# A change to a kernel

A Trainium2 kernel in raw Bass. Each change is traced through the code before it is run; then its result is given, and at the end why.

## The inputs

The reference program's inputs, by name, type and shape:

~~~text
x: float32 [50000, 256]
src: int32 [25000]
dst: int32 [25000]
edge_weight: float32 [25000]
L0_gnn_W: float32 [256, 256]
L1_gnn_W1: float32 [256, 1024]
L1_gnn_b1: float32 [1024]
L1_gnn_gamma: float32 [1024]
L1_gnn_beta: float32 [1024]
L1_gnn_W2: float32 [1024, 256]
L1_gnn_b2: float32 [256]
~~~

## The kernel

This version passes the check below. Parts that the changes do not touch are left out, as marked.

~~~python
def gnn_program(nc, x, src, dst, edge_weight, W, W1, b1, gamma, beta, W2, b2, out):
    from contextlib import ExitStack
    import concourse.bass as bass
    from concourse import mybir
    F32, F32R, I32 = mybir.dt.float32, mybir.dt.float32r, mybir.dt.int32
    ALU = mybir.AluOpType
    ACT = mybir.ActivationFunctionType
    P = 128
    N, D = x.shape
    E = src.shape[0]
    HID = W1.shape[1]
    KB = D // P
    MB = HID // P
# ... lines 14 to 23 left out
    AHEAD = 4
# ... lines 25 to 27 left out
    ROWS = 4
    CHUNK = P * ROWS
    FULL_CHUNKS = N // CHUNK
    TAIL_NODES = N - FULL_CHUNKS * CHUNK
    TAIL_ROWS = 3
    TAIL_P = TAIL_NODES // TAIL_ROWS
    assert TAIL_P * TAIL_ROWS == TAIL_NODES and TAIL_P <= P and TAIL_P % 16 == 0
    CHUNKS = FULL_CHUNKS + 1
# ... lines 36 to 49 left out
    with ExitStack() as ctx:
        def sb(name, shape, dt=F32):
            return ctx.enter_context(nc.sbuf_tensor(name, shape, dt))
        def sem(name):
            return ctx.enter_context(nc.semaphore(name))
# ... lines 55 to 59 left out
        before = sb("before", [P, P])
# ... lines 61 to 75 left out
        norm_now = [sb(f"norm_now{s}", [P, 2, ROWS]) for s in range(2)]
# ... lines 77 to 87 left out
        def carve(arena, start, *shape):
            size = 1
            for n in shape:
                size *= n
            names = "abcd"[:len(shape)]
            flat = arena[:, start:start + size]
            tile = flat.rearrange(f"p ({' '.join(names)}) -> p {' '.join(names)}", **dict(zip(names, shape))) if len(shape) > 1 else flat
            return tile, start + size
        SLOT = QUAD * D
        LOADS = 4
# ... lines 98 to 104 left out
        BOTH_LAYERS = (RING[1] + 5) * SLOT + 2 * QUAD * QUAD * P + 2 * QUAD * P
# ... lines 106 to 116 left out
        rows_lo = [carve(edge_rows, (2 + s) * SLOT, QUAD, D)[0] for s in range(2)]
        summed_hi, summed_lo = (carve(edge_rows, 4 * SLOT + s * KB * QUAD * P, KB, QUAD * P)[0] for s in range(2))
        SQUARE = 32
        BANDS = P // SQUARE
        CB = D // SQUARE
        HALF = CHUNK // 2
        PAIRS = MB // 2
# ... lines 124 to 126 left out
        HT_SIZE = H_PARTS * HALF
        late_r = sb("late_r", [P, 4 * HT_SIZE + 8 * CHUNK], F32R)
        hT_hi = [carve(late_r, s * HT_SIZE, HT_SIZE)[0] for s in range(2)]
        hT_lo = [carve(late_r, (2 + s) * HT_SIZE, HT_SIZE)[0] for s in range(2)]
        hid_hi = [carve(late_r, 4 * HT_SIZE + m * CHUNK, CHUNK)[0] for m in range(4)]
        hid_lo = [carve(late_r, 4 * HT_SIZE + (4 + m) * CHUNK, CHUNK)[0] for m in range(4)]
        gram_in = [carve(late_r, s * ROWS * 2 * D, ROWS, 2, D)[0] for s in range(2)]
        late = sb("late", [P, BOTH_LAYERS - (4 * HT_SIZE + 8 * CHUNK)])
        agg_in = [carve(late, s * SLOT, ROWS, D)[0] for s in range(LOADS)]
# ... lines 136 to 142 stand in the diff
        x1_rows = sb("x1_rows", [P, LOADS * SLOT])
        x1_in = [carve(x1_rows, s * SLOT, ROWS, D)[0] for s in range(LOADS)]
        x1_out = x1_in[2:4]
        w1_f = sb("w1_f", [P, KB, HID])[:, :, :]
        w2_f = sb("w2_f", [P, MB, D])[:, :, :]
        w1_cov = w2_f.rearrange("p m d -> p (m d)").rearrange("p (k n) -> p k n", k=KB)
        w1_mixed = w2_f.rearrange("p m d -> p (m d)").rearrange("p (f g n) -> p f g n", f=4, g=PAIRS)
        w1_hi = sb("w1_hi", [P, WEIGHT_PARTS, PAIRS, P], F32R)[:, :, :, :]
        w1_lo = sb("w1_lo", [P, WEIGHT_PARTS, PAIRS, P], F32R)[:, :, :, :]
        w2_hl = sb("w2_hl", [P, MB, 2, D], F32R)[:, :, :, :]
        node_std = sb("node_std", [P, CHUNKS, ROWS])
        node_rstd = sb("node_rstd", [P, CHUNKS, ROWS])
        node_shift = sb("node_shift", [P, CHUNKS, ROWS])
        hid_rows = sb("hid_rows", [P, 2 * CHUNK])
        hid = [carve(hid_rows, s * CHUNK, CHUNK)[0] for s in range(2)]
        gram_sum, mu_row, cov0, cov1 = (carve(hid_rows, s * D, D)[0] for s in range(4))
        cov = [cov0, cov1]
        h_rows = sb("h_rows", [P, 2 * SLOT])
# ... lines 161 to 180 left out
        pool_gate = sem("pool_gate")
        class Layer:
            def __init__(self, n):
# ... lines 184 to 191 left out
                self.gathered = [sem(f"gathered_L{n}_{s}") for s in range(RING[n])]
# ... lines 193 to 209 left out
                self.scattered = [sem(f"scattered_L{n}_{s}") for s in range(2)]
                self.retired = sem(f"retired_L{n}")
        layers = [Layer(0), Layer(1)]
        stats_loaded = [sem(f"stats_loaded{s}") for s in range(2)]
        stats_taken = sem("stats_taken")
        stats_done = sem("stats_done")
        node_std_ready = sem("node_std_ready")
        gram_x_loaded = [sem(f"gram_x_loaded{s}") for s in range(LOADS)]
# ... lines 218 to 223 stand in the diff
        gram_used = sem("gram_used")
        bn_pe = sem("bn_pe")
        bn_act = sem("bn_act")
        bn_ready = sem("bn_ready")
        w12_split = sem("w12_split")
# ... lines 229 to 232 left out
        turned_ready = sem("turned_ready")
        hT_stored = sem("hT_stored")
        hT_loaded = sem("hT_loaded")
        t1_ready = sem("t1_ready")
        t2_ready = sem("t2_ready")
# ... lines 238 to 244 stand in the diff
        u3_read = sem("u3_read")
        up_ready = sem("up_ready")
        up_done = sem("up_done")
        hid_ready = sem("hid_ready")
        hid_hi_ready = sem("hid_hi_ready")
        hid_lo_ready = sem("hid_lo_ready")
# ... lines 251 to 257 left out
        class Turn:
# ... lines 259 to 265 left out
            def slot(self, slots):
                assert self.per % slots == 0
                return self.base % slots
            def use(self, slots):
                return self.i * (self.per // slots) + self.base // slots if self.per else self.base // slots
# ... lines 271 to 274 left out
        def turns(eng, total, head, tail, step, loop=None, per=AHEAD):
            for t in range(head):
                step(Turn(0, 0, t))
            passes = (total - head - tail) // per
            def body(i):
                for u in range(per):
                    step(Turn(i, per, head + u))
            if loop:
                loop(passes, body)
            else:
                with eng.Fori(0, passes) as i:
                    body(i)
            for t in range(head + passes * per, total):
                step(Turn(0, 0, t))
        assert LOADS == 4
        MAIN_PASSES = (CHUNKS - 1 - 3) // LOADS
        def shape_of(n):
            return (TAIL_P, TAIL_ROWS) if isinstance(n, int) and n == CHUNKS - 1 else (P, ROWS)
        def has(n, ahead):
            return not isinstance(n, int) or n + ahead < CHUNKS
        def is_first(n):
            return isinstance(n, int) and n == 0
        def following(n, s, k):
            return n + 1, (s + 1) % LOADS, (k if s < LOADS - 1 else k + 1)
        def width(n):
            return shape_of(n)[1] * P
        def turn_of(s, k):
            return 2 * k + s // 2
        def after_next(n, s, k):
            return following(*following(n, s, k))
        def quarters(i):
            pair = ps_a[:, 2 * (i % 2):2 * (i % 2) + 2, :].rearrange("p t (v x) -> p (t v) x", v=2)
            return pair
        def band_rows(table, n):
            if isinstance(n, int) and n == CHUNKS - 1:
                start, whole = FULL_CHUNKS * CHUNK, TAIL_P // SQUARE
# ... lines 311 to 324 left out
        def main_schedule(eng, step, loop=None):
# ... lines 326 to 336 left out
        def chunk_schedule(eng, step, single=2):
# ... lines 338 to 350 left out
        def _(sp):
            sp.sem_inc(out_retired, 2)
            def pieces(table):
                return table[0:N, :].rearrange("n d -> (n d)").rearrange("(i a e) -> i a e", i=COPY_PIECES, a=COPY_PARTS)
            def copy_piece(i):
                if i >= 2:
                    sp.wait_ge(x1_copied[i % 2], 16 * (i // 2))
                sp.dma_start(pieces(x1_table)[i], pieces(x)[i]).then_inc(x1_copied[i % 2], 16)
# ... lines 359 to 385 left out
            def load_stats(c, s, k):
                sp.wait_ge(stats_taken, c + 1)
                sp.dma_start(tile_of(x1_in[s], c), chunk_of(x1_table, c)).then_inc(stats_loaded[s], 16)
            chunk_schedule(sp, load_stats)
            sp.wait_ge(stats_taken, CHUNKS + 2)
            def load_gram_x(t):
                s = t.slot(LOADS)
                sp.dma_start(tile_of(x1_in[s], t.n), chunk_of(x1_table, t.n)).then_inc(gram_x_loaded[s], 16)
            def load_gram_agg(t):
                s = t.slot(LOADS)
                sp.dma_start(tile_of(agg_in[s], t.n), chunk_of(agg_table, t.n)).then_inc(gram_a_loaded[s], 16)
            def load_gram(t):
                if t.n_above(LOADS - 1):
                    sp.wait_ge(gram_h, t.n + 1)
# ... lines 400 to 405 left out
            sp.wait_ge(gram_h, CHUNKS + LOADS)
            def load_main(n, s):
                sp.dma_start(tile_of(x1_in[s % 2], n), chunk_of(x1_table, n)).then_inc(main_loaded[s % 2], 16)
                sp.dma_start(tile_of(agg_in[s % 2], n), chunk_of(agg_table, n)).then_inc(main_loaded[s % 2], 16)
# ... lines 410 to 412 left out
            def turn_h(n):
# ... lines 414 to 419 left out
                sp.wait_ge(hT_stored, 16 * BANDS * n + 16 * BANDS)
                sp.dma_start(hT_f[:, 0:KB * width(n)].rearrange("p (k t) -> p k t", k=KB),
                             hT_table[:, 0:width(n)].rearrange("(k p) t -> p k t", p=P)).then_inc(hT_loaded, 16)
            def store(n, s, k):
# ... lines 424 to 434 left out
                sp.sem_inc(out_retired, 1)
# ... lines 436 to 455 left out
        def _(pool):
# ... lines 457 to 473 left out
            for l in layers:
                pool.sem_inc(l.retired, AHEAD)
            def gather(l, op):
                g, a = op // QUAD, op % QUAD
                if a == 0 and g >= l.ring:
                    pool.wait_ge(l.normed_ready, g - l.ring + 1)
                    pool.sem_inc(pool_gate, 1)
# ... lines 481 to 496 left out
            for l in layers:
# ... lines 498 to 508 left out
                pool.sem_inc(pool_gate, 1)
                for t in range(GROUPS):
# ... lines 511 to 516 left out
                    pool.sem_inc(l.retired, 1)
            def add_agg(n, s, k):
# ... lines 519 to 524 left out
                pool.tensor_tensor(by_square[0:p, 0:j, :, :],
                                   relu_ln[0][0:p, 0:j, :].rearrange("p j (c e) -> p j c e", e=SQUARE),
                                   agg_in[s % 2][0:p, 0:j, :].rearrange("p j (c e) -> p j c e", e=SQUARE), ALU.add).then_inc(h_ready, 1)
            def mix_h(n):
                half = width(n) // 2
                b12, b11, b22, b21 = (hT_f[:, q * half:(q + 1) * half] for q in range(4))
                t1, t2, t3, t4 = (t_f[:, q * half:(q + 1) * half] for q in range(4))
                pool.wait_ge(hT_loaded, 16 * n + 16)
                if not is_first(n):
                    pool.wait_ge(hT_lo_ready, 2 * n)
                pool.tensor_tensor(t1, b12, b11, ALU.subtract).then_inc(t1_ready, 1)
                pool.tensor_tensor(t3, b22, b12, ALU.subtract)
                pool.wait_ge(t1_ready, n + 1)
                pool.tensor_tensor(t2, b22, t1, ALU.subtract).then_inc(t2_ready, 1)
                pool.wait_ge(t2_ready, n + 1)
                pool.tensor_tensor(t4, b21, t2, ALU.subtract).then_inc(t_ready, 1)
            def main(n, s, k):
                if has(n, 1):
                    mix_h(n + 1)
                if has(n, 3):
                    pick_norm(n + 3, (s + 1) % 2)
                if has(n, 2):
                    add_agg(*after_next(n, s, k))
# ... lines 548 to 553 stand in the diff
            pick_norm(2, 0)
            add_agg(1, 1, 0)
            mix_h(0)
            main_schedule(pool, main)
        @block.scalar
        def _(act):
            def load_edges(tile, ids, loaded):
                for p0, p1, cols in ((0, EVEN_ROWS, COLS), (EVEN_ROWS, FULL_EDGE_ROWS, COLS), (FULL_EDGE_ROWS, P, LAST_EDGES)):
                    act.dma_start(tile[p0:p1, 0:cols], ids[p0 * COLS:p0 * COLS + (p1 - p0) * cols].rearrange(
# ... lines 563 to 573 left out
            act.activation(wT_hi[:, :, :].rearrange("p k o -> p (k o)"), ps_a[:, 0, 0:KB * D], ACT.Copy).then_inc(wT_ready, 1)
            for l in layers:
                act.sem_inc(l.message_ready, 2)
                act.sem_inc(l.targets_ready, 1)
            act.wait_ge(consts_ready, 2)
            def take_targets(l, t):
# ... lines 580 to 582 left out
                act.activation(targets_sb[s], ps_a[:, 0, :], ACT.Copy).then_inc(l.targets_ready, 1)
# ... lines 584 to 598 left out
            def weigh(l, t):
                s = t.slot(2)
                act.wait_ge(l.normed_ready, t.n + 1)
                for a in range(QUAD):
                    act.activation(rows_hi[s][:, a, :], normed[s][:, a, :], ACT.Copy,
                                   scale=info_now[t.slot(AHEAD)][:, QUAD + a:QUAD + a + 1]).then_inc(l.rows_hi_ready, 1)
            def take_sums(l, t):
                for kb in range(KB):
                    act.wait_ge(l.summed, t.n * KB + kb + 1)
                    act.activation(summed_hi[:, kb, :], ps_a[:, 2 + kb, :], ACT.Copy).then_inc(l.sums_hi_ready, 1)
            def take_message(l, t):
# ... lines 610 to 612 left out
                act.activation(message[s].rearrange("p (u a) d -> p u (a d)", u=2), ps_b[:, 2 * s:2 * s + 2, :],
                               ACT.Copy).then_inc(l.message_ready, 1)
# ... lines 615 to 627 left out
            for l in layers:
# ... lines 629 to 631 left out
                    for t in range(GROUPS + 1):
                        edges(l, Turn(0, 0, t))
                else:
                    turns(act, GROUPS + 1, 1, 3, lambda t: edges(l, t), per=l.ring)
            act.wait_ge(stats_done, CHUNKS)
# ... lines 637 to 643 stand in the diff
            def gram_norm(t):
                s = t.slot(LOADS)
                act.wait_ge(norm_picked, t.n + 1)
                act.wait_ge(gram_x_loaded[s], t.use(LOADS) * 16 + 16)
                act.wait_ge(gram_h, t.n + LOADS - 1)
                relu_norm(t.n, t.slot(2), s).then_inc(gram_relu, 1)
            def gram(t):
                s = t.slot(2)
                if (t + 1).below(CHUNKS):
                    gram_norm(t + 1)
                act.wait_ge(gram_h, t.n + LOADS + 1)
                act.wait_ge(gram_used, t.n + 1)
                p, j = shape_of(t.n)
                act.activation(gram_in[s][0:p, 0:j, 0, :], h[s][0:p, 0:j, :], ACT.Copy).then_inc(gram_hi, 1)
            gram_norm(Turn(0, 0, 0))
            turns(act, CHUNKS, 0, 4, gram)
            def prepare(n, s, k, half):
                p, j = shape_of(n)
                if half == 0:
                    act.wait_ge(norm_picked, CHUNKS + n + 1)
                    act.wait_ge(main_loaded[s % 2], 32 * turn_of(s, k) + 32)
                    if not is_first(n):
                        act.wait_ge(h_ready, n)
                for r in halves(j)[half]:
                    ins = act.activation(relu_ln[0][0:p, r, :], x1_in[s % 2][0:p, r, :], ACT.Relu,
                                         scale=norm_now[s % 2][0:p, 0, r:r + 1], bias=norm_now[s % 2][0:p, 1, r:r + 1])
                if half == 1:
                    ins.then_inc(ln_ready, 1)
            act.wait_ge(gram_used, CHUNKS + 2)
            act.activation(gram0[:, :], ps_a[:, 0, :], ACT.Copy)
            act.activation(gram1[:, :], ps_a[:, 1, 0:D + P], ACT.Copy).then_inc(bn_act, 1)
            def take_hT(n, s):
                half = width(n) // 2
                act.wait_ge(hT_loaded, 16 * n + 16)
                act.activation(hT_hi[s % 2][:, 0:T1 * half], hT_f[:, half:4 * half], ACT.Copy).then_inc(hT_hi_ready, 1)
            def take_mixed(n, s):
                half = width(n) // 2
                act.wait_ge(t_ready, n + 1)
                act.activation(hT_hi[s % 2][:, T1 * half:H_PARTS * half], t_f[:, 0:4 * half], ACT.Copy).then_inc(hT_hi_ready, 1)
            prepare(0, 0, 0, 0)
            prepare(0, 0, 0, 1)
            prepare(1, 1, 0, 0)
            prepare(1, 1, 0, 1)
            take_hT(0, 0)
            take_mixed(0, 0)
            act.wait_ge(bn_pe, 3 + KB)
            act.activation(bn_std[:, :], ps_b[:, 1, 0:MB], ACT.Sqrt, bias=eps_col[:, :]).then_inc(bn_act, 1)
            def relu_hidden(n, m):
                w = width(n)
                i, lower = m // 2, m % 2
                act.wait_ge(up_done, MB * n + m + 1)
                if not lower:
                    act.wait_ge(u3_read, PAIRS * n + i + 1)
                if m >= 2 or not is_first(n):
                    act.wait_ge(hid_lo_ready, MB * n + m - 1)
# ... lines 699 to 730 stand in the diff
                def __init__(self):
                    self.before, self.n = 0, 0
                def then(self, ins):
                    self.n += 1
                    ins.then_inc(dve_step, 1)
                    return self.n
                def wait(self, number=None):
                    dve.wait_ge(dve_step, self.before + (self.n if number is None else number))
            chain = Chain()
            def looped(count, per, body):
                start = chain.before + chain.n
                with dve.Fori(0, count) as i:
                    chain.before, chain.n = i * per + start, 0
                    body(i)
                    assert chain.n == per, chain.n
                chain.before, chain.n = start + count * per, 0
            dve.wait_ge(ids_blank, 3)
            dve.wait_ge(info_loaded, 3 * LOAD_PARTS)
            for n in range(2):
# ... lines 750 to 754 left out
                dve.tensor_tensor(edge_info[n][:, :, 2 * QUAD:3 * QUAD], edge_info[n][:, :, 2 * QUAD:3 * QUAD],
                                  edge_info[n][:, :, 0:QUAD], ALU.subtract).then_inc(info_built, 1)
# ... lines 757 to 762 left out
            def row_statistics(l, t):
                dve.wait_ge(l.gathered[t.slot(l.ring)], (t.use(l.ring) + 1) * (16 * QUAD))
# ... lines 765 to 767 left out
            def row_aggregates(l, t, number):
                chain.wait(number)
# ... lines 770 to 779 left out
            def row_shift(l, t, number):
                s = t.slot(2)
                chain.wait(number)
                dve.scalar_tensor_tensor(row_norm[s][:, 1, :], row_moments[s][:, :, 0], -1.0, row_norm[s][:, 0, :],
                                         ALU.mult, ALU.mult).then_inc(l.norm_ready, 1)
# ... lines 785 to 793 left out
            def compare_before(l, t):
                s = t.slot(2)
                dve.wait_ge(l.same_ready, t.n + 3)
                dve.tensor_tensor(same_before[s], same_diagonal[s].bitcast(F32),
                                  before[:, :].rearrange("p (a q) -> p a q", a=1).to_broadcast([P, QUAD, P]),
                                  ALU.mult).then_inc(l.before_ready, 1)
# ... lines 800 to 806 left out
            def sums_low(l, t, kb):
                dve.wait_ge(l.sums_hi_ready, t.n * KB + kb + 1)
                dve.tensor_tensor(summed_lo[:, kb, :], ps_a[:, 2 + kb, :], summed_hi[:, kb, :].bitcast(F32),
                                  ALU.subtract).then_inc(l.sums_lo_ready, 1)
# ... lines 811 to 814 left out
            def scatter_rows(l, t, number):
                chain.wait(number)
                dve.wait_ge(l.retired, t.n + 1)
                dve.tensor_tensor(scatter_now[t.slot(AHEAD)][:, :], shift[:, :], info_now[t.slot(AHEAD)][:, 0:QUAD],
                                  ALU.add).then_inc(l.scatter_ready, 1)
# ... lines 820 to 825 left out
            def node_aggregates(c, s, number):
                p, j = shape_of(c)
                chain.wait(number)
                dve.sem_inc(stats_taken, 1)
# ... lines 830 to 832 left out
            def keep_aggregates(c, s, number):
                p, j = shape_of(c)
                chain.wait(number)
# ... lines 836 to 876 left out
            dve.sem_inc(stats_taken, 2)
            dve.sem_inc(gram_h, LOADS)
            for l in layers:
                dve.sem_inc(l.same_ready, 2)
                dve.sem_inc(l.scatter_ready, 2)
            dve.sem_inc(gram_lo, 2)
# ... lines 883 to 885 left out
            dve.tensor_tensor(wT_lo[:, :, :].rearrange("p k o -> p (k o)"), ps_a[:, 0, 0:KB * D],
                              wT_hi[:, :, :].rearrange("p k o -> p (k o)").bitcast(F32), ALU.subtract).then_inc(wT_ready, 1)
            EDGE = 3
            NODE = 4
            for l in layers:
# ... lines 891 to 897 left out
                SPLIT_AT = 8
                first = (1, SPLIT_AT)[l.n]
# ... lines 900 to 925 left out
                def edge_pass(i):
                    for u in range(l.ring):
                        edge_step(l, Turn(i, l.ring, first + u))
                if passes:
                    looped(passes, l.ring * (EDGE + NODE * l.n), edge_pass)
                for t in range(first + passes * l.ring, GROUPS):
# ... lines 932 to 935 left out
            chain.then(dve.scalar_tensor_tensor(node_shift[:, :, :], node_moments[:, :, :, 0], -1.0, node_rstd[:, :, :],
                                                ALU.mult, ALU.mult))
            chain.wait()
            def pick_norm(c, s):
                dve.tensor_copy(norm_now[s][:, 0, :], node_rstd[:, bass.ds(c, 1), :].rearrange("p c j -> p (c j)"))
                dve.tensor_copy(norm_now[s][:, 1, :], node_shift[:, bass.ds(c, 1), :].rearrange("p c j -> p (c j)")).then_inc(norm_picked, 1)
            pick_norm(0, 0)
            pick_norm(1, 1)
# ... lines 944 to 953 stand in the diff
                s, p, j = t.slot(2), *shape_of(t.n)
                if (t + 1).below(CHUNKS):
                    gram_add(t + 1)
                dve.wait_ge(gram_hi, t.n + 1)
                dve.tensor_tensor(gram_in[s][0:p, 0:j, 1, :], h[s][0:p, 0:j, :], gram_in[s][0:p, 0:j, 0, :].bitcast(F32),
                                  ALU.subtract).then_inc(gram_lo, 1)
            gram_add(Turn(0, 0, 0))
            turns(dve, CHUNKS, 0, 4, gram)
            pick_norm(0, 0)
            pick_norm(1, 1)
            def hT_low(n, s, mixed):
                half = width(n) // 2
# ... lines 966 to 973 stand in the diff
                    dve.wait_ge(hT_stored, 16 * BANDS * n)
                dve.transpose(h_turned, h[0].rearrange("p j d -> p (j d)")).then_inc(turned_ready, 1)
            dve.wait_ge(gram_used, CHUNKS + 2)
            chain.then(dve.tensor_scalar(gram_sum[:, :], ps_a[:, 2, 0:D], 1.0 / N, None, ALU.mult))
            chain.wait()
            dve.scalar_tensor_tensor(mu_row[:, :], ps_a[:, 2, D:2 * D], 1.0 / N, gram_sum[:, :], ALU.mult,
                                     ALU.add).then_inc(bn_act, 1)
            dve.wait_ge(bn_act, 2)
            chain.then(dve.tensor_tensor(cov[0][:, :], gram0[:, 0:D], gram0[:, D:2 * D], ALU.add))
            chain.then(dve.tensor_tensor(cov[1][:, P:D], gram1[:, 0:P], gram1[:, D:D + P], ALU.add))
            dve.wait_ge(bn_pe, 1)
            chain.wait()
            chain.then(dve.tensor_tensor(cov[0][:, :], cov[0][:, :], ps_b[:, 0, 0:D], ALU.add))
            chain.then(dve.tensor_tensor(cov[1][:, P:D], cov[1][:, P:D], ps_b[:, 0, D:D + P], ALU.add))
            chain.then(dve.tensor_scalar(mu_col[:, :], ps_b[:, 3, 0:KB], 1.0 / P, None, ALU.mult))
            chain.wait()
            chain.then(dve.scalar_tensor_tensor(cov[0][:, :], cov[0][:, :], 1.0 / N, ps_b[:, 1, 0:D], ALU.mult, ALU.subtract))
            dve.scalar_tensor_tensor(cov[1][:, P:D], cov[1][:, P:D], 1.0 / N, ps_b[:, 2, P:D], ALU.mult,
                                     ALU.subtract).then_inc(bn_act, 1)
# ... lines 993 to 995 left out
            for i in range(KB):
                dve.wait_ge(bn_pe, 3 + i)
                dve.tensor_tensor(w1_cov[:, i, :].rearrange("p (a n) -> p a n", a=2),
                                  w1_f[:, i, :].rearrange("p (a n) -> p a n", a=2),
                                  ps_a[:, 2 * i:2 * i + 2, :], ALU.mult).then_inc(bn_act, 1)
            dve.wait_ge(bn_act, 4 + KB)
            dve.tensor_tensor(w1_cov[:, 0, :], w1_cov[:, 0, :], w1_cov[:, 1, :], ALU.add).then_inc(bn_act, 1)
            hT_low(0, 0, False)
            hT_low(0, 0, True)
            dve.wait_ge(bn_pe, 3 + KB)
            chain.then(dve.tensor_tensor(bn_mean[:, :], ps_b[:, 2, 0:MB], b1_v, ALU.add))
# ... lines 1007 to 1009 left out
            chain.then(dve.tensor_tensor(bn_scale[:, :], bn_scale[:, :], gamma_v, ALU.mult))
            chain.then(dve.tensor_tensor(bn_mean[:, :], b1_v, bn_mean[:, :], ALU.subtract))
            chain.wait()
            chain.then(dve.tensor_tensor(bn_bias[:, :], bn_scale[:, :], bn_mean[:, :], ALU.mult))
            chain.wait()
            dve.tensor_tensor(bn_bias[:, :], bn_bias[:, :], beta_v, ALU.add).then_inc(bn_ready, 1)
            def add_p5_to_u2(n, i):
# ... lines 1017 to 1034 stand in the diff
                if half == 0:
                    dve.wait_ge(out_retired, n + 1)
                    dve.wait_ge(down_half, n + 1)
                else:
                    dve.wait_ge(down_done, MB * n + MB)
                chain.then(dve.tensor_tensor(out_sb[s % 2][0:p, bands, :], ps_b[0:p, bands, 0:D],
                                             b2_bc[0:p, :].rearrange("p (a d) -> p a d", a=1).to_broadcast([p, 2, D]), ALU.add))
                chain.wait()
                dve.tensor_tensor(out_sb[s % 2][0:p, bands, :], out_sb[s % 2][0:p, bands, :], ps_b[0:p, bands, D:2 * D],
                                  ALU.add).then_inc(down_read, 1)
            def finish(n, s, k):
                p = width(n) // BANDS
                dve.wait_ge(down_read, 2 * n + 2)
                dve.wait_ge(x1_out_loaded[s % 2], 16 * ROWS * turn_of(s, k) + moved_rows(n))
                dve.scalar_tensor_tensor(out_sb[s % 2][0:p, :, :], out_sb[s % 2][0:p, :, :], 0.0, x1_out[s % 2][0:p, :, :],
                                         ALU.max, ALU.add).then_inc(out_ready, 1)
# ... lines 1051 to 1077 stand in the diff
            hidden_low(CHUNKS - 1, MB - 1)
            read_down(*end[0:2], 0)
            read_down(*end[0:2], 1)
            finish(*end)
        @block.tensor
        def _(pe):
            for l in layers:
                pe.sem_inc(l.message_done, 2)
                pe.sem_inc(l.counted, 2)
            pe.sem_inc(gram_used, 2)
# ... lines 1088 to 1158 left out
            def gram(t):
                s, p, j = t.slot(2), *shape_of(t.n)
                pe.wait_ge(gram_lo, t.n + 3)
                for r in range(j):
                    first = not t.per and t.n == 0 and r == 0
                    last = not t.per and t.n == CHUNKS - 1 and r == j - 1
# ... lines 1165 to 1188 left out
            for m in range(MB):
# ... lines 1190 to 1192 left out
            def product(n, s, i, number):
                weight, part, to, first = {1: (A11, B11, 0, True), 2: (A12, B21, 0, False), 3: (S4, B22, 3, False),
                                           4: (A22, T4, 2, False), 5: (S1, T1, 1, True), 6: (S2, T2, 2, False),
                                           7: (S3, T3, 2, False)}[number]
                half = width(n) // 2
                cols = slice(part * half, (part + 1) * half)
                terms = ((w1_hi, hT_hi), (w1_hi, hT_lo), (w1_lo, hT_hi))
                for t, (w_part, h_part) in enumerate(terms):
                    ins = pe.matmul(quarters(i)[:, to, 0:half], w_part[:, weight, i, :], h_part[s % 2][:, cols],
                                    start=(first and t == 0), stop=(t == len(terms) - 1), skip_group_check=True)
                return ins
            def p5(n, s, i):
                if i == 0:
                    pe.wait_ge(hT_lo_ready, 2 * n + 2)
                if i >= 2 or not is_first(n):
# ... lines 1208 to 1214 stand in the diff
                product(n, s, i, 2)
            def p7_p3(n, s, i):
                pe.wait_ge(u2_read, PAIRS * n + i + 1)
                product(n, s, i, 7)
                product(n, s, i, 3).then_inc(up_done, 1)
            def p4(n, s, i):
                pe.wait_ge(hid_ready, MB * n + 2 * i + 1)
                product(n, s, i, 4).then_inc(up_done, 1)
            def down(n, m, a):
                p = width(n) // BANDS
                if a == 0:
                    pe.wait_ge(hid_hi_ready, MB * n + m + 1)
                    pe.wait_ge(hid_lo_ready, MB * n + m + 1)
                if m == 0 and a % 2 == 0 and not is_first(n):
                    pe.wait_ge(down_read, 2 * n - 1 + a // 2)
                w2 = w2_hl[:, m, :, :].rearrange("p t d -> p (t d)")
                at = (a if m % 2 else (a + 2) % BANDS) * p
                pe.matmul(ps_b[0:p, a, :], hid_hi[m % 4][:, at:at + p], w2, start=(m == 0), stop=(m == MB - 1), skip_group_check=True)
                ins = pe.matmul(ps_b[0:p, a, 0:D], hid_lo[m % 4][:, at:at + p], w2[:, 0:D], start=False, stop=(m == MB - 1),
                                skip_group_check=True)
                if a == BANDS - 1:
# ... lines 1236 to 1250 stand in the diff
                    ins = pe.matmul(ps_b[:, 1, m:m + 1], w1_cov[:, 0, m * P:(m + 1) * P], ones[:, 0:1], start=True, stop=True)
                ins.then_inc(bn_pe, 1)
            column_sums()
            pe.wait_ge(w12_split, 1)
            for t in (1, 3):
# ... lines 1256 to 1265 stand in the diff
                        elif step == "1":
                            p1(n, s, i)
                        elif step == "62":
                            p6_p2(n, s, i)
                        elif step == "73":
                            p7_p3(n, s, i)
                        elif step == "4":
                            if i > 0:
                                p4(n, s, i - 1)
# ... lines 1275 to 1290 stand in the diff
    from concourse import mybir
    from concourse.bass_utils import run_bass_kernel_spmd
    nc = bacc.Bacc("TRN2", target_bir_lowering=False, num_devices=1)
    given = dict(x=x, src=src, dst=dst, edge_weight=edge_weight, W=L0_gnn_W, W1=L1_gnn_W1, b1=L1_gnn_b1,
                 gamma=L1_gnn_gamma, beta=L1_gnn_beta, W2=L1_gnn_W2, b2=L1_gnn_b2)
# ... lines 1296 to 1303 left out
~~~

## The check

Each version is built for the chip and then run in the instruction-level simulator with its race detector on. The run must end, and the outputs must be finite and agree with the reference within bounds. A version can fail by a data race, a semaphore race, a deadlock, NaN or inf, wrong values, a read of memory that it has not written, or a refusal by the build. The simulator fills memory that was never written with NaN and refuses most reads of bytes that still belong to an earlier tile.

## Change 1, to the kernel above

~~~diff
--- before.py
+++ after.py
@@ -136,7 +136,7 @@
         t_f = carve(late, 2 * SLOT, 4 * HALF)[0]
         hT_f = carve(late, 3 * SLOT, KB * CHUNK)[0]
         relu_ln = [carve(late, (4 + s) * SLOT, ROWS, D)[0] for s in range(2)]
-        p5_sb = carve(late, 5 * SLOT, HALF)[0]
+        p5_sb = [carve(late, 5 * SLOT + s * HALF, HALF)[0] for s in range(2)]
         gram0, at = carve(late, 6 * SLOT, 2 * D)
         gram1, at = carve(late, at, D + P)
         assert at <= BOTH_LAYERS - (4 * HT_SIZE + 8 * CHUNK)
@@ -218,6 +218,7 @@
         gram_a_loaded = [sem(f"gram_a_loaded{s}") for s in range(LOADS)]
         norm_picked = sem("norm_picked")
         gram_relu = sem("gram_relu")
+        gram_last_row = sem("gram_last_row")
         gram_h = sem("gram_h")
         gram_hi = sem("gram_hi")
         gram_lo = sem("gram_lo")
@@ -238,7 +239,7 @@
         t_ready = sem("t_ready")
         hT_hi_ready = sem("hT_hi_ready")
         hT_lo_ready = sem("hT_lo_ready")
-        p1_done = sem("p1_done")
+        p1_p5_done = sem("p1_p5_done")
         p1_p5_taken = sem("p1_p5_taken")
         p6_done = sem("p6_done")
         u2_read = sem("u2_read")
@@ -548,6 +549,16 @@
             def pick_norm(c, s):
                 pool.tensor_copy(norm_now[s][:, 0, :], node_rstd[:, bass.ds(c, 1), :].rearrange("p c j -> p (c j)"))
                 pool.tensor_copy(norm_now[s][:, 1, :], node_shift[:, bass.ds(c, 1), :].rearrange("p c j -> p (c j)")).then_inc(norm_picked, 1)
+            def gram_norm(t):
+                s, (p, j) = t.slot(2), shape_of(t.n)
+                r = j - 1
+                pool.wait_ge(norm_picked, t.n + 1)
+                pool.wait_ge(gram_x_loaded[t.slot(LOADS)], t.use(LOADS) * 16 + 16)
+                pool.wait_ge(gram_h, t.n + LOADS - 1)
+                pool.sem_inc(pool_gate, 1)
+                pool.tensor_scalar(relu_ln[s][0:p, r, :], x1_in[t.slot(LOADS)][0:p, r, :], norm_now[s][0:p, 0, r:r + 1],
+                                   norm_now[s][0:p, 1, r:r + 1], ALU.mult, ALU.add).then_inc(gram_last_row, 1)
+            turns(pool, CHUNKS, 0, 4, gram_norm)
             pool.wait_ge(gram_used, CHUNKS + 2)
             add_agg(0, 0, 0)
             pool.wait_ge(norm_picked, CHUNKS + 2)
@@ -637,7 +648,7 @@
             act.activation(node_std[:, :, :], node_moments[:, :, :, 1], ACT.Sqrt, bias=eps_col[:, :]).then_inc(node_std_ready, 1)
             def relu_norm(c, s, load):
                 p, j = shape_of(c)
-                for r in range(j):
+                for r in range(j - 1):
                     ins = act.activation(relu_ln[s][0:p, r, :], x1_in[load][0:p, r, :], ACT.Relu,
                                          scale=norm_now[s][0:p, 0, r:r + 1], bias=norm_now[s][0:p, 1, r:r + 1])
                 return ins
@@ -699,32 +710,55 @@
                 from_ps = quarters(i)[:, 1:3, 0:w // 2] if lower else quarters(i)[:, 0:4:3, 0:w // 2]
                 act.activation(hid[m % 2][:, 0:w].rearrange("p (v x) -> p v x", v=2), from_ps, ACT.Relu,
                                scale=bn_scale[:, m:m + 1], bias=bn_bias[:, m:m + 1]).then_inc(hid_ready, 1)
+            def hidden_high(n, m):
+                w = width(n)
                 if m >= 4 or not is_first(n):
                     act.wait_ge(down_done, MB * n + m - 3)
                 act.wait_ge(hid_ready, MB * n + m + 1)
                 act.activation(hid_hi[m % 4][:, 0:w], hid[m % 2][:, 0:w], ACT.Copy).then_inc(hid_hi_ready, 1)
             def take_p1_p5(n, i):
                 half = width(n) // 2
-                act.wait_ge(p1_done, PAIRS * n + i + 1)
+                act.wait_ge(p1_p5_done, PAIRS * n + i + 1)
                 act.activation(quarters(i)[:, 2, 0:half], quarters(i)[:, 0, 0:half], ACT.Copy)
-                act.activation(p5_sb[:, 0:half], quarters(i)[:, 1, 0:half], ACT.Copy).then_inc(p1_p5_taken, 1)
+                act.activation(p5_sb[i % 2][:, 0:half], quarters(i)[:, 1, 0:half], ACT.Copy).then_inc(p1_p5_taken, 1)
             def main(n, s, k):
-                for i in range(PAIRS):
-                    take_p1_p5(n, i)
-                    if i == 3 and has(n, 1):
-                        take_mixed(n + 1, s + 1)
-                    if i > 0:
-                        relu_hidden(n, 2 * i - 1)
-                    elif not is_first(n):
-                        relu_hidden(n - 1, MB - 1)
-                    if i < 2 and has(n, 2):
-                        prepare(*after_next(n, s, k), i)
-                    if i == 2 and has(n, 1):
-                        take_hT(n + 1, s + 1)
-                    relu_hidden(n, 2 * i)
+                first = is_first(n)
+                if not first:
+                    relu_hidden(n - 1, 6)
+                take_p1_p5(n, 0)
+                if not first:
+                    hidden_high(n - 1, 6)
+                    relu_hidden(n - 1, 7)
+                if has(n, 2):
+                    prepare(*after_next(n, s, k), 0)
+                if not first:
+                    hidden_high(n - 1, 7)
+                take_p1_p5(n, 1)
+                relu_hidden(n, 0)
+                hidden_high(n, 0)
+                relu_hidden(n, 1)
+                hidden_high(n, 1)
+                relu_hidden(n, 2)
+                take_p1_p5(n, 2)
+                hidden_high(n, 2)
+                relu_hidden(n, 3)
+                hidden_high(n, 3)
+                if has(n, 2):
+                    prepare(*after_next(n, s, k), 1)
+                if has(n, 1):
+                    take_hT(n + 1, s + 1)
+                relu_hidden(n, 4)
+                take_p1_p5(n, 3)
+                if has(n, 1):
+                    take_mixed(n + 1, s + 1)
+                hidden_high(n, 4)
+                relu_hidden(n, 5)
+                hidden_high(n, 5)
             act.wait_ge(bn_ready, 1)
             main_schedule(act, main)
-            relu_hidden(CHUNKS - 1, MB - 1)
+            for m in (6, 7):
+                relu_hidden(CHUNKS - 1, m)
+                hidden_high(CHUNKS - 1, m)
         @block.vector
         def _(dve):
             class Chain:
@@ -944,10 +978,11 @@
             def gram_add(t):
                 s, p, j = t.slot(2), *shape_of(t.n)
                 dve.wait_ge(gram_relu, t.n + 1)
+                dve.wait_ge(gram_last_row, t.n + 1)
                 dve.wait_ge(gram_a_loaded[t.slot(LOADS)], t.use(LOADS) * 16 + 16)
                 dve.wait_ge(gram_lo, t.n + 1)
-                dve.tensor_tensor(h[s][0:p, 0:j, :], relu_ln[s][0:p, 0:j, :], agg_in[t.slot(LOADS)][0:p, 0:j, :],
-                                  ALU.add).then_inc(gram_h, 1)
+                dve.scalar_tensor_tensor(h[s][0:p, 0:j, :], relu_ln[s][0:p, 0:j, :], 0.0, agg_in[t.slot(LOADS)][0:p, 0:j, :],
+                                         ALU.max, ALU.add).then_inc(gram_h, 1)
                 if (t + 2).below(CHUNKS):
                     pick_norm(t.n + 2, s)
             def gram(t):
@@ -966,8 +1001,8 @@
                 blocks = slice(T1 * half, H_PARTS * half) if mixed else slice(0, T1 * half)
                 whole = t_f[:, 0:4 * half] if mixed else hT_f[:, half:4 * half]
                 dve.wait_ge(hT_hi_ready, 2 * n + (2 if mixed else 1))
-                dve.tensor_tensor(hT_lo[s % 2][:, blocks], whole, hT_hi[s % 2][:, blocks].bitcast(F32),
-                                  ALU.subtract).then_inc(hT_lo_ready, 1)
+                dve.scalar_tensor_tensor(hT_lo[s % 2][:, blocks], whole, 1.0, hT_hi[s % 2][:, blocks].bitcast(F32),
+                                         ALU.mult, ALU.subtract).then_inc(hT_lo_ready, 1)
             def turn_squares(n):
                 dve.wait_ge(h_ready, n + 1)
                 if not is_first(n):
@@ -1017,18 +1052,18 @@
                 half = width(n) // 2
                 dve.wait_ge(p1_p5_taken, PAIRS * n + i + 1)
                 dve.wait_ge(p6_done, PAIRS * n + i + 1)
-                dve.tensor_tensor(quarters(i)[:, 3, 0:half], quarters(i)[:, 2, 0:half], p5_sb[:, 0:half], ALU.add).then_inc(u2_read, 1)
+                dve.tensor_tensor(quarters(i)[:, 3, 0:half], quarters(i)[:, 2, 0:half], p5_sb[i % 2][:, 0:half], ALU.add).then_inc(u2_read, 1)
             def add_p5_to_u3(n, i):
                 half = width(n) // 2
                 dve.wait_ge(up_done, MB * n + 2 * i + 1)
-                dve.tensor_tensor(quarters(i)[:, 1, 0:half], quarters(i)[:, 2, 0:half], p5_sb[:, 0:half], ALU.add).then_inc(u3_read, 1)
+                dve.tensor_tensor(quarters(i)[:, 1, 0:half], quarters(i)[:, 2, 0:half], p5_sb[i % 2][:, 0:half], ALU.add).then_inc(u3_read, 1)
             def hidden_low(n, m):
                 w = width(n)
                 dve.wait_ge(hid_hi_ready, MB * n + m + 1)
                 if m >= 4 or not is_first(n):
                     dve.wait_ge(down_done, MB * n + m - 3)
-                dve.tensor_tensor(hid_lo[m % 4][:, 0:w], hid[m % 2][:, 0:w], hid_hi[m % 4][:, 0:w].bitcast(F32),
-                                  ALU.subtract).then_inc(hid_lo_ready, 1)
+                dve.scalar_tensor_tensor(hid_lo[m % 4][:, 0:w], hid[m % 2][:, 0:w], 1.0, hid_hi[m % 4][:, 0:w].bitcast(F32),
+                                         ALU.mult, ALU.subtract).then_inc(hid_lo_ready, 1)
             def read_down(n, s, half):
                 p = width(n) // BANDS
                 bands = slice(2 * half, 2 * half + 2)
@@ -1051,27 +1086,36 @@
             def preceding(n, s, k):
                 return n - 1, (s - 1) % LOADS, (k if s > 0 else k - 1)
             def main(n, s, k):
-                for i in range(PAIRS):
-                    before = not (is_first(n) and i == 0)
-                    last = (n, 2 * i) if i else (n - 1, MB)
-                    if i == 0 and has(n, 1):
-                        turn_squares(n + 1)
-                    if i == 1 and not is_first(n):
-                        read_down(n - 1, s - 1, 0)
-                    if i == 2 and not is_first(n):
-                        finish(*preceding(n, s, k))
-                    if i == 3 and has(n, 1):
-                        hT_low(n + 1, s + 1, False)
-                    if before:
-                        hidden_low(last[0], last[1] - 2)
-                    add_p5_to_u2(n, i)
-                    if i == 1 and not is_first(n):
-                        read_down(n - 1, s - 1, 1)
-                    if i == 3 and has(n, 1):
-                        hT_low(n + 1, s + 1, True)
-                    if before:
-                        hidden_low(last[0], last[1] - 1)
-                    add_p5_to_u3(n, i)
+                first = is_first(n)
+                if has(n, 1):
+                    turn_squares(n + 1)
+                add_p5_to_u2(n, 0)
+                add_p5_to_u3(n, 0)
+                if not first:
+                    hidden_low(n - 1, 6)
+                    hidden_low(n - 1, 7)
+                add_p5_to_u2(n, 1)
+                hidden_low(n, 0)
+                add_p5_to_u3(n, 1)
+                hidden_low(n, 1)
+                if not first:
+                    read_down(n - 1, s - 1, 0)
+                add_p5_to_u2(n, 2)
+                if not first:
+                    read_down(n - 1, s - 1, 1)
+                hidden_low(n, 2)
+                add_p5_to_u3(n, 2)
+                if not first:
+                    finish(*preceding(n, s, k))
+                hidden_low(n, 3)
+                if has(n, 1):
+                    hT_low(n + 1, s + 1, False)
+                add_p5_to_u2(n, 3)
+                hidden_low(n, 4)
+                if has(n, 1):
+                    hT_low(n + 1, s + 1, True)
+                add_p5_to_u3(n, 3)
+                hidden_low(n, 5)
             main_schedule(dve, main, loop=lambda passes, body: looped(passes, 2 * LOADS, body))
             end = CHUNKS - 1, (CHUNKS - 1) % LOADS, (CHUNKS - 1) // LOADS
             hidden_low(CHUNKS - 1, MB - 2)
@@ -1208,7 +1252,7 @@
                     pe.wait_ge(hid_ready, MB * n + 2 * i - 2)
                 product(n, s, i, 5)
             def p1(n, s, i):
-                product(n, s, i, 1).then_inc(p1_done, 1)
+                product(n, s, i, 1).then_inc(p1_p5_done, 1)
             def p6_p2(n, s, i):
                 pe.wait_ge(p1_p5_taken, PAIRS * n + i + 1)
                 product(n, s, i, 6).then_inc(p6_done, 1)
@@ -1236,15 +1280,12 @@
                     ins.then_inc(down_done, 1)
                 elif m == MB - 1 and a == 1:
                     ins.then_inc(down_half, 1)
-            def downs(n, i):
-                groups = {0: [(n - 1, 5), (n - 1, 6)], 1: [(n - 1, 7), (n, 0)], 2: [(n, 0), (n, 1), (n, 2)], 3: [(n, 3), (n, 4)]}[i]
-                for n_of, m in groups:
-                    if is_first(n) and m >= 5:
-                        continue
-                    for a in range(BANDS):
-                        if m == 0 and (a < 2) != (i == 1):
-                            continue
-                        yield n_of, m, a
+            LAG = 17
+            def downs(n):
+                for number in range(MB * BANDS - LAG, MB * BANDS):
+                    yield None if is_first(n) else (n - 1, number // BANDS, number % BANDS)
+                for number in range(MB * BANDS - LAG):
+                    yield n, number // BANDS, number % BANDS
             def column_sums():
                 pe.wait_ge(bn_act, 5 + KB)
                 for m in range(MB):
@@ -1256,10 +1297,10 @@
                 ins = pe.matmul(ps_a[:, t, :], w1_hi[:, 0, 0, :], w2_hl[:, 0, :, :].rearrange("p t d -> p (t d)"), start=True, stop=True)
             ins.then_inc(up_ready, 1)
             pe.wait_ge(up_ready, 1)
-            ORDER = ("5 1 ddd 4 d 62 dd 73 dd", "dd 5 1 dd 4 62 dd 73", "5 1 ddddd 4 d 62 dd 73 dd", "5 1 ddd 4 d 62 dd 73 dd")
+            ORDER = ("5 d 1 dd 4 d 62 dd 73", "5 1 dddd 62 d 4 73", "dddd 5 1 4 dd 62 dd 73", "5 1 ddddddd 4 d 62 dd 73 ddd")
             def main(n, s, k):
+                pieces = downs(n)
                 for i in range(PAIRS):
-                    pieces = list(downs(n, i))
                     for step in ORDER[i].split():
                         if step == "5":
                             p5(n, s, i)
@@ -1275,16 +1316,18 @@
                             elif not is_first(n):
                                 p4(n - 1, s - 1, PAIRS - 1)
                         else:
-                            for piece in pieces[0:len(step)]:
-                                down(*piece)
-                            pieces = pieces[len(step):]
-                    for piece in pieces:
-                        down(*piece)
+                            for _ in step:
+                                piece = next(pieces)
+                                if piece:
+                                    down(*piece)
+                assert next(pieces, None) is None
             main_schedule(pe, main)
+            left = [(CHUNKS - 1, number // BANDS, number % BANDS) for number in range(MB * BANDS - LAG, MB * BANDS)]
+            for piece in left[0:4]:
+                down(*piece)
             p4(CHUNKS - 1, CHUNKS - 1, PAIRS - 1)
-            for m in range(5, MB):
-                for a in range(BANDS):
-                    down(CHUNKS - 1, m, a)
+            for piece in left[4:]:
+                down(*piece)
 def kernel(x, src, dst, edge_weight, L0_gnn_W, L1_gnn_W1, L1_gnn_b1, L1_gnn_gamma, L1_gnn_beta, L1_gnn_W2, L1_gnn_b2):
     import numpy as np
     import concourse.bacc as bacc
~~~

### Trace

1. Hunks in order.
- `p5_sb` becomes two HALF slices at `5 * SLOT`.
- `gram_last_row` is added, and `p1_done` is renamed.
- Pool gets `gram_norm`, which writes the last row of `relu_ln[s]`. ACT's `relu_norm` stops at `j - 1`.
- ACT's `relu_hidden` is split into relu and `hidden_high`, and ACT's `main` is rewritten.
- DVE's `gram_add`, `hT_low` and `hidden_low` become `scalar_tensor_tensor`, and DVE's `main` is reordered.
- PE: `downs` becomes a 32-piece stream with `LAG = 17`, `ORDER` changes, and so does the tail.

2. Space. `p5_sb` takes 2*HALF = CHUNK = 512 words from `5 * SLOT`; `gram0` starts at `6 * SLOT`. SLOT is QUAD*D, and D ≥ P with QUAD 4 gives at least 512. It fits. It still lies over `relu_ln[1]`, whose last use is in the gram phase, and `prepare` uses only `relu_ln[0]`.

3. Is Pool's row safe? Reads: `x1_in` after `gram_x_loaded`, and `norm_now[s]` after `norm_picked >= t.n+1`. Write: `relu_ln[s]` after `gram_h >= t.n + 3`. `gram_h` starts at 4, so t=0 and t=1 pass once the seed is in, and t=2 needs 5, which is `gram_add(0)` done with slot 0. Middle t=10 needs 13, which is gram_add(8). `gram_add` now waits `gram_last_row, t.n + 1` before reading, so `pick_norm(t.n+2, s)` and SP's reload (`gram_h, t.n + 1`) both follow Pool's read.

4. The last chunk has j = 3: ACT rows 0 and 1, Pool row 2. The tail of `turns(pool, CHUNKS, 0, 4, ...)` is at least four unrolled turns, so the short chunk gets an integer n. Pool omits Relu, but `gram_add` does `max 0.0, add` over all rows, and max on an already rectified row changes nothing. Operands are fp32 SBUF, so the ban on GpSimd touching PSUM does not arise.

5. Could Pool write `relu_ln` while older edge data lives there? The layout of the edge arena is left out. Pool's own edge program precedes, and `norm_picked` follows `node_std_ready` on ACT, which stands after ACT's edge work. The order is the one ACT's row writes rely on.

6. The new `scalar_tensor_tensor` forms compute whole*1.0 − hi, the same values. All operands are in SBUF; the in-order forms and 3-D shapes are as in `finish`.

7. Piece counts. ORDER d's: 1+2+1+2 = 6, 4+1 = 5, 4+2+2 = 8, 7+1+2+3 = 13, total 32 = 17 + 15. The assert holds. Pieces 15..31 of n-1 are m3a3 to m7a3, then 0..14 of n are m0a0 to m3a2. The end list has 17: four, p4, thirteen.

8. Steady chunk, first quarter. ACT `relu_hidden(n-1,6)` needs 73(3), u3_read(3) and hl4, all from the preceding trip. PE runs p5, #15, p1, #16–17 (m4, hl4 done), then p4(n-1,3) on hid_ready 8(n-1)+7, met by relu 6. ACT take0 feeds 62; DVE `turn_squares(n+1)` then `add_p5_to_u2(0)` feeds 73(0). #20 is m5a0 and needs hl5, the last DVE step of the previous trip. No cycle so far.

9. Second quarter. PE p5(1) waits hid_ready 8n (relu 7), which needs p4 (issued) and hl5. `hidden_high(n-1,7)` needs down_done for m3, which is #15. ACT take1 then relu 0, which needs hid_lo 8n−1 (hl6); DVE does hl6 after u3(0). PE #24 (m6a0) needs hl6; 62 needs take1; p4(n,0) needs relu 0; 73(1) needs u2(1), after hl7. `hidden_high(n,0)` needs m4 of n-1, #19, already issued. DVE u3(1) needs up_done 8n+3: p4(0) and 73(1). Consistent.

10. Third quarter. DVE `read_down(n-1, 0)` waits `down_half`, given by #29, at the head of ORDER[2], before any wait on u2(2). PE p4(1) needs relu 2: u3(1) and hl0, done. 62 needs take2, after relu 2. m0a0 of n waits down_read 2n−1, given by the first read_down. `read_down` half 1 needs #31, issued before 62. `hidden_high(n,2)` needs #27 and high 3 needs #31.

11. Fourth quarter. PE m0a2 waits down_read 2n; m2a0 needs hl2. p4(2) needs relu 4, behind `prepare` half 1 and `take_hT(n+1)`, whose squares DVE turned at the start of the trip. Pool's `mix_h(n+1)` needs only hT_loaded and hT_lo_ready 2n+2, so `take_mixed` ends. u2(3) stands behind `hT_low(n+1, False)`, fed by take_hT. High 4 needs m0a3 (#3), high 5 needs m1 (#7). SP's order in this loop is partly left out; turning still precedes finishing, as its waits would expect.

12. First chunk: None pieces are skipped; high 4 needs down_done 1, from #3. Last: #15–18 issue, relu 6 releases p4, high 7 needs #15; hl6 and hl7 on DVE follow.

13. `p5_sb[i % 2]` reuse: take2 follows relu 0, which waited u3_read for pair 0; take3 follows relu 2 (pair 1); take0 and take1 of the next chunk follow relu 6 (pair 3). Each earlier reader is finished.

14. PSUM banks. Pairs alternate between banks 0–1 and 2–3 of `ps_a`. p5(i) waits hid_ready 8n+2i−2, the last relu of pair i−2. Within a pair: take, p6/p2, u2 (bank b while p2 is in bank a), p7/p3, u3, relu, p4, each gated by its semaphore. The Trainium skill's PSUM page makes any two engines on one bank and quadrant a collision; none remains. In `ps_b`, read_down half 0 takes bands 0–1 while #30–31 write bands 2–3; m0's start waits for the reads.

15. `hid[m % 2]`: relu m waits hid_lo 8n+m−1, which is hl(m−2), itself after high(m−2). `hid_hi`/`hid_lo[m % 4]` wait down_done of m−4. `looped` still counts two chain steps per chunk, both from `read_down`.

16. Weighing: no fault appears. The riskiest new access is Pool's write into `relu_ln[s]`, closed by `gram_h >= t.n + LOADS - 1` and by `dve.wait_ge(gram_last_row, t.n + 1)`. What remains open is SP's unseen waits. The forecast is a pass.

Verdict before the run: it passes the check (chance of passing: 87 in 100).

### Result

The version passed the check. It also gave the right result on a Trainium2 chip.

## Why change 1 passed

A near version failed with a data race:

~~~text
RaceCondition: Single-core race (core 0)
WRITE(late) without proper synchronization with prior op READ(late) which is DVE instruction #3391, but this WRITE is only synchronized with DVE instructions through #3390.
Prior Instruction I-10486 : DVE TensorTensor wait:S[up_done]>=1 out=[dt.float32@ps_a_set+256:[[2048, 128], [1, 256]]] in=[dt.float32@ps_a_set+512:[[2048, 128], [1, 256]], dt.float32@late_set+5120:[[7168, 128], [1, 256]]] op=AluOpType.add  update:S[u3_read]++1
Current Instruction I-5454 : ACT Activation out=[dt.float32@late_set+5120:[[7168, 128], [1, 256]]] in=[dt.float32@ps_a_set+1280:[[2048, 128], [1, 256]], 0, 1, 0] func=ActivationFunctionType.Copy  update:S[p1_p5_taken]++1
~~~

From that version to this one (the hunks that bear on the fault; 2 others are left out):

~~~diff
--- before.py
+++ after.py
@@ -137,5 +137,5 @@
         hT_f = carve(late, 3 * SLOT, KB * CHUNK)[0]
         relu_ln = [carve(late, (4 + s) * SLOT, ROWS, D)[0] for s in range(2)]
-        p5_sb = carve(late, 5 * SLOT, HALF)[0]
+        p5_sb = [carve(late, 5 * SLOT + s * HALF, HALF)[0] for s in range(2)]
         gram0, at = carve(late, 6 * SLOT, 2 * D)
         gram1, at = carve(late, at, D + P)
@@ -721,5 +721,5 @@
                 act.wait_ge(p1_p5_done, PAIRS * n + i + 1)
                 act.activation(quarters(i)[:, 2, 0:half], quarters(i)[:, 0, 0:half], ACT.Copy)
-                act.activation(p5_sb[:, 0:half], quarters(i)[:, 1, 0:half], ACT.Copy).then_inc(p1_p5_taken, 1)
+                act.activation(p5_sb[i % 2][:, 0:half], quarters(i)[:, 1, 0:half], ACT.Copy).then_inc(p1_p5_taken, 1)
             def main(n, s, k):
                 first = is_first(n)
@@ -1053,9 +1053,9 @@
                 dve.wait_ge(p1_p5_taken, PAIRS * n + i + 1)
                 dve.wait_ge(p6_done, PAIRS * n + i + 1)
-                dve.tensor_tensor(quarters(i)[:, 3, 0:half], quarters(i)[:, 2, 0:half], p5_sb[:, 0:half], ALU.add).then_inc(u2_read, 1)
+                dve.tensor_tensor(quarters(i)[:, 3, 0:half], quarters(i)[:, 2, 0:half], p5_sb[i % 2][:, 0:half], ALU.add).then_inc(u2_read, 1)
             def add_p5_to_u3(n, i):
                 half = width(n) // 2
                 dve.wait_ge(up_done, MB * n + 2 * i + 1)
-                dve.tensor_tensor(quarters(i)[:, 1, 0:half], quarters(i)[:, 2, 0:half], p5_sb[:, 0:half], ALU.add).then_inc(u3_read, 1)
+                dve.tensor_tensor(quarters(i)[:, 1, 0:half], quarters(i)[:, 2, 0:half], p5_sb[i % 2][:, 0:half], ALU.add).then_inc(u3_read, 1)
             def hidden_low(n, m):
                 w = width(n)
~~~

The easiest place to break is `p5_sb`. ACT's new order issues `take_p1_p5(n, 1)` before `relu_hidden(n, 0)`. That relu holds `act.wait_ge(u3_read, PAIRS * n + i + 1)`, the only printed ACT wait on DVE's second read of the copy. In the passing kernel the loop ran `relu_hidden(n, 2 * i)` after each take, so pair i was read before take i+1 overwrote it.

The near version had the new order with one buffer. Its message shows this. The prior read is DVE's add with `wait:S[up_done]>=1`, reading `late_set+5120`, so pair 0 of the first chunk. The current write is ACT's Copy from `ps_a_set+1280`, quarter 1 of pair 1, to the same bytes. DVE was ordered only through #3390, and the read is #3391.

`p5_sb[i % 2]` sends pair 1 to the other half. Each reuse then follows a wait: take 2 comes after relu 0 (pair 0 read), take 3 after relu 2 (pair 1), and the next chunk's takes 0 and 1 after relu 6 (pair 3).

The deciding rule comes from the message and code: an overwrite must be ordered after the earlier read. PE's order, p5 before p1 in every pair, does not supply that order.

The trace in hindsight. Step 13 decided it: it named the relu waits that separate each `p5_sb` half's readers from its next writer, the point at which the near version failed. Step 16 instead ranked Pool's row write as riskiest; the near run points at `p5_sb`, though no run shows Pool's write without its waits.

The piece counts (6, 5, 8, 13, total 32), the `gram_h` values and the `hid_lo` counts recompute. The 5120 offset gives a SLOT of 1024, which bears out step 2's space claim.

Step 5 rested on left-out layout and edge lines, and steps 11 and 16 left SP's unseen waits open; the passing check settles these for the simulator, and the reported chip result was also right.

To carry over. When a reorder moves a scratch write ahead of the instruction whose wait used to cover the scratch's last read, find for each slot the wait that now orders that read before the next write. If one slot cannot be covered, check that alternating slots leave such a wait between reuses.
